# A change to a kernel

A Trainium2 kernel in raw Bass. Each change is traced through the code before it is run; then its result is given, and at the end why.

## The inputs

From the reference program:

~~~python
kernel_name = 'mk_seq_postln_d1_jaxref_r8_5dfa99'
~~~

The reference program's inputs, by name, type and shape:

~~~text
L0_attn_x: float32 [4, 1024, 128]
L0_attn_Wq: float32 [128, 128]
L0_attn_bq: float32 [128]
L0_attn_Wk: float32 [128, 128]
L0_attn_bk: float32 [128]
L0_attn_Wv: float32 [128, 128]
L0_attn_bv: float32 [128]
L0_attn_Wo: float32 [128, 128]
L0_attn_bo: float32 [128]
L0_ffn_router_prob: float32 [4, 256, 4]
L0_ffn_norm_w: float32 [128]
L0_ffn_norm_b: float32 [128]
L0_ffn_q_w: float32 [128, 128]
L0_ffn_q_b: float32 [128]
L0_ffn_k_w: float32 [128, 128]
L0_ffn_k_b: float32 [128]
L0_ffn_v_w: float32 [128, 128]
L0_ffn_v_b: float32 [128]
L0_ffn_o_w: float32 [128, 128]
L0_ffn_o_b: float32 [128]
~~~

## The kernel

This version passes the check below. Parts that the changes do not touch are left out, as marked.

~~~python
from contextlib import ExitStack
import concourse.bass as bass
from concourse import mybir
ALU = mybir.AluOpType
ACT = mybir.ActivationFunctionType
AX_X = mybir.AxisListType.X
F32 = mybir.dt.float32
BF16 = mybir.dt.bfloat16
I32 = mybir.dt.int32
P = 128
B = 4
T = 1024
D = 128
TT = T // P
EPS = 1e-5
H1 = 16
HD1 = D // H1
TOP = T // 5
HALF = TOP // 2
PAIRS = H1 // 2
H2 = 8
HD2 = D // H2
SEG = 4
K_SLOTS = (0, 1, 0, 1, 2, 0)
Q_SLOTS = (0, 0, 1, 1, 0, 2)
SLOTS = len(K_SLOTS)
ROWS = 16 * SLOTS
GUARD = 2
KR = ROWS + GUARD
VW = 32
QTS = 4
RING = 4
M_BANKS = 3
AHEAD = 2
SHIFTS = tuple(range(28, 0, -3)) + (0,)
ROUNDS = len(SHIFTS)
class Layer:
    def __init__(self, index):
        self.one = index == 1
        self.units = PAIRS if self.one else 2 * H2
        self.u0 = 0 if self.one else PAIRS
        self.qw = HALF if self.one else P
        self.nq = QTS * self.qw
        self.scale = HD1 ** -0.5 if self.one else D ** -0.5
        self.hd = HD1 if self.one else HD2
    def slot(self, u):
        return (u if self.one else u // 2) % RING
    def q0(self, u):
        return 0 if self.one else u % 2 * self.nq
L1, L2 = Layer(1), Layer(2)
BANK_STEPS = {"q", "k", "v", "norm", "round", "position", "at", "y", "xt", "q2", "k2", "v2", "ft", "fo"}
PREPARE = ([(1, "q", 0), (2, "q", 1), (3, "squares", 0), (3, "k", 0), (4, "k", 1), (4, "norm", 0), (5, "norm", 1)]
           + [(s, "round", r) for r, s in enumerate((6, 7, 8, 9, 10, 12, 13, 14, 16, 17, 18))]
           + [(19, "positions", 0), (20, "positions", 1), (21, "positions", 2), (21, "positions", 3)]
           + [(19, "v", 0), (20, "v", 1), (22, "position", 0)]
           + [(21 + s // 2, "spread", s) for s in range(SLOTS)])
BETWEEN_1 = [(2, "at", 0), (3, "at", 1), (4, "y", 0), (5, "y", 1), (6, "norm1", 0), (9, "norm2", 0), (12, "norm3", 0),
             (13, "xt", 0), (14, "xt", 1), (15, "q2", 0), (16, "q2", 1), (17, "k2", 0), (18, "k2", 1),
             (19, "v2", 0), (20, "v2", 1)]
BETWEEN_2 = [(2, "at", 0), (3, "at", 1), (4, "y", 0), (5, "y", 1), (6, "norm1", 0), (8, "norm2", 0), (10, "norm3", 0),
             (11, "xt", 0), (12, "xt", 1), (13, "q2", 0), (14, "q2", 1), (15, "k2", 0), (16, "k2", 1),
             (21, "v2", 0), (22, "v2", 1)]
FINISH = [(7, "ft", 0), (8, "ft", 1), (9, "fo", 0), (10, "fo", 1), (11, "norm4", 0), (14, "norm5", 0)]
SEL_VECTOR, SEL_VECTOR_ALONE = 6, 12
VECTOR_STEPS = {"first": 57, "loop1": 110, "last1": 58, "head2": 66, "loop2": 67, "last2": 62, "end": 1}
class Segment:
    def __init__(self, name, before, times, layer=None, after=None, prepare=False, between=False, finish=False):
        self.name, self.layer, self.next_layer = name, layer, after
        self.prepare, self.between, self.finish = prepare, between, finish
        self.units = n = layer.units if layer else 0
        self.slot_kt = (1, 4, 6, 7) if layer is L1 else (1, 5)
        self.slots = len(self.slot_kt)
        self.steps = {}
        for on, todo in ((prepare, PREPARE), (between, BETWEEN_1 if layer is L1 else BETWEEN_2), (finish, FINISH)):
            for slot, step, i in todo if on else ():
                self.steps.setdefault(slot, []).append((step, i))
        order = []
        if layer is None:
            order += [x for slot in sorted(self.steps) for x in self.steps[slot]]
            order += [("gather", 0), ("gather", 1), ("guard", 0)] if after else []
        for u in range(n):
            at = [self.steps.get(u * self.slots + j, []) for j in range(self.slots)]
            guard = [("guard", u + 1)] if self.has(u + 1) else []
            turn = [("turn", u - 1)] if u else []
            if layer.one:
                if u + AHEAD < n or after is L1:
                    order += [("gather", u + AHEAD)]
                order += at[0] + turn + guard + at[1] + ([("scatter", u - 1)] if u else []) + at[2] + at[3]
            else:
                order += at[0] + guard + turn + at[1]
        if layer:
            order += [("turn", n - 1)] + ([("scatter", n - 1)] if layer.one else [])
        uses = [x for x in order if x[0] in ("gather", "guard", "turn", "scatter")]
        self.index = {key: i for i, key in enumerate(uses)}
        steps = [x for x in order if x[0] in BANK_STEPS]
        self.step_index = {key: i for i, key in enumerate(steps)}
        self.uses, self.step_uses, self.times = len(uses), len(steps), times
        self.before_x, self.before_y = before
        self.after = self.before_x + times * len(uses), self.before_y + times * len(steps)
    def has(self, u):
        return u < self.units or self.next_layer is not None
    def layer_of(self, u):
        return self.layer if u < self.units else self.next_layer
    def unit(self, u):
        if u < self.units:
            return self.layer, self.batch, u
        if self.next_layer is self.layer:
            return self.layer, self.batch + 1, u - self.units
        return self.next_layer, 0, u - self.units
    def loads(self, u):
        n = self.units
        if self.layer.one:
            if u + 3 < n or self.next_layer is L1:
                return [u + 3]
            return [n + 2 * (u - 6)] if u >= 6 else []
        return [u + 4] if u % 2 == 0 and self.has(u + 4) else []
    def x0(self):
        return self.it * self.uses + self.before_x
    def at(self, it, batch, other=None, done=None):
        self.it, self.batch, self.other, self.done = it, batch, other, done
        return self
    def x(self, *key):
        return self.it * self.uses + (self.before_x + self.index[key])
    def y(self, *key):
        return self.it * self.step_uses + (self.before_y + self.step_index[key])
# ... lines 126 to 133 left out
    out, before = [], (0, 0)
    for name, times, what in plan:
        out.append(Segment(name, before, times, **what))
        before = out[-1].after
    return out
def run(engine, body):
    first, loop1, last1, head2, loop2, last2, end = segments()
    body(first.at(0, None, 0))
    with engine.Fori(0, B - 1) as i:
        body(loop1.at(i, i, i + 1))
    body(last1.at(0, B - 1, 0))
    body(head2.at(0, 0, 1))
    with engine.Fori(0, B - 2) as i:
        body(loop2.at(i, i + 1, i + 2, i))
    body(last2.at(0, B - 1, None, B - 2))
    body(end.at(0, None, None, B - 1))
def build(nc, t_in, out):
    ctx = ExitStack()
    with ctx:
        def sb(name, shape, dt=F32):
            return ctx.enter_context(nc.sbuf_tensor(name, shape, dt))
        def ps(name, shape, dt=F32):
            return ctx.enter_context(nc.psum_tensor(name, shape, dt))
        def sem(name):
            return ctx.enter_context(nc.semaphore(name))
        def dram(name, shape, dt):
            return nc.dram_tensor(name, shape, dt, kind="Internal").ap()
# ... lines 161 to 213 left out
        mv = sb("mv", [P, TT, 2])
        var = sb("var", [P, TT])
        rstd = sb("rstd", [P, TT])
        eps_t = sb("eps_t", [P, TT])
        power = sb("power", [P, TT])
        keys = sb("keys", [KR, RING, T], BF16)
        queries = sb("queries", [KR, RING, T], BF16)
        values = sb("values", [P, RING, TT * 2 * VW])
        sel = sb("sel", [P, 2, 2, TT, TOP], BF16)
        sel_t = sb("sel_t", [HALF, 2, 2, 2, T], BF16)
        pos_b = sb("pos_b", [HALF, 2, 2, T], BF16)
        probs = sb("probs", [P, RING, 512])
        mx2 = sb("mx_halves", [P, 2, QTS, 2])
        mx = sb("mx", [P, QTS])
        mx_rest = sb("mx_rest", [P, QTS])
        g_part = sb("g_part", [P, 2, GUARD, QTS], BF16)
        g_row = sb("g_row", [GUARD * QTS, RING, P], BF16)
        pv_sb = sb("pv_sb", [P, 2, P])
        den = sb("den", [P, QTS])
        o_sel = sb("o_sel", [HALF, QTS, HD1])
        o_rest = sb("o_rest", [HALF, QTS, HD1])
        o_part = sb("o_part", [HALF, 2, QTS, 3, HD1], BF16)
        mbank = [ps(f"mbank{i}", [P, 512]) for i in range(M_BANKS)]
        sbank = [ps(f"sbank{i}", [P, 512]) for i in range(2)]
        vbank = ps("vbank", [P, 512])
        xbank = ps("xbank", [P, 512])
        ybank = ps("ybank", [P, 512])
        xbank_b, ybank_b = xbank[:, :].bitcast(BF16), ybank[:, :].bitcast(BF16)
        w_in, w_zero = sem("weights_loaded"), sem("weights_zeroed")
        c_pool, c_vec, c_rdy = sem("constants_pool"), sem("constants_vector"), sem("constants_ready")
        xT_in, mid_in, fin_in_s = sem("xT_loaded"), sem("between_loaded"), sem("finish_loaded")
        n2_rdy, cnt_rdy, pos_rdy = sem("norms_ready"), sem("count_ready"), sem("positions_ready")
        pos_out = sem("positions_stored")
        qp_rdy, kp_rdy, qs_rdy = sem("q_parts_ready"), sem("k_parts_ready"), sem("q_slots_ready")
        k1_out, qk2_out = sem("k1_parts_stored"), sem("second_parts_stored")
        p_step, v_step = sem("pool_step"), sem("vector_step")
        kv_in = [sem(f"unit_loaded{i}") for i in range(RING)]
        pb_in = [sem(f"position_rows_loaded{i}") for i in range(2)]
        sel_v, sel_p, selt_v = sem("sel_vector"), sem("sel_pool"), sem("sel_t_ready")
        max_mm, max_red = sem("max_scores"), sem("max_reduced")
        gp_rdy, on_rdy = sem("guard_parts"), sem("outputs_normed")
        x_mm, x_read = sem("unit_bank_written"), sem("unit_bank_read")
        y_mm, y_read = sem("step_bank_written"), sem("step_bank_read")
        guard_in = [sem(f"guard_rows_loaded{i}") for i in range(RING)]
        score_mm, exp_done, pv_mm, pv_ev = sem("scores"), sem("exponentials"), sem("values_added"), sem("values_copied")
        att_out, p_var = sem("attention_stored"), sem("variance_eps")
        x1_rdy, x1_out, xh_rdy = sem("x1_ready"), sem("x1_stored"), sem("x_hat_ready")
        sd_rdy, rt_rdy = sem("variance_ready"), sem("deviation_ready")
        y_rdy, y_out = sem("output_ready"), sem("output_stored")
        p_hold, v_hold, s_hold = sem("pool_hold"), sem("vector_hold"), sem("dma_hold")
        FREE_S, FREE_M, FREE_P, FREE_V, FREE_A = 2, 2, RING, 1, 16
        def unit_no(b, L, u):
            return b * 8 + u if L.one else b * 16 + (B * 8 + u)
        def tile_no(b, L, u, kt):
            return b * (8 * TT) + (u * TT + kt) if L.one else b * (16 * TT) + ((B * 8 + u) * TT + kt)
        def half_no(b, L, u, q, c):
            h = 2 * q + c
            return b * (8 * 2 * QTS) + (u * 2 * QTS + h) if L.one else \
                b * (16 * 2 * QTS) + ((B * 8 + u) * 2 * QTS + h)
        def kv_count(b, L, u):
            return b * 64 + 32 * (u // RING + 1) if L.one else b * 96 + (B * 64 + 48 * (u // 2 // RING + 1))
        def guard_count(b, L, u):
            return b * 64 + 32 * (u // RING + 1) if L.one else b * 128 + (B * 64 + 32 * (u // RING + 1))
        def att_stored(b, L):
            return b * 16 + (FREE_A if L.one else 16 * B + FREE_A)
        def norm_no(seg, which):
            first = {"last1": 0, "head2": 2, "loop2": 4, "last2": 2 * B, "end": 2 * B + 1}[seg.name]
            if seg.name == "loop2":
                return seg.it * 3 + (first + which)
            if seg.name in ("last2", "end"):
                return first + (B - 2)
            return first + which
        def dve_tiles(seg):
            return SEL_VECTOR_ALONE if seg.layer is None else SEL_VECTOR
        def slot_read(engine, seg, u):
            if u >= 3 and ("gather", u - 2) not in seg.index:
                engine.wait_ge(x_mm, seg.x0())
            elif u >= 2 or seg.units:
                engine.wait_ge(x_mm, seg.x("gather", u - 2) + 1)
        block = ctx.enter_context(nc.Block())
        @block.sync
        def _(sp):
# ... lines 296 to 300 left out
            for i, name in enumerate(("bk", "q_b", "k_b", "norm_w", "norm_b")):
                sp.dma_start(cols[:, i:i + 1], t_in[name]).then_inc(w_in, 16)
            sp.sem_inc(att_out, FREE_A)
            sp.wait_ge(w_zero, 2)
            for e in range(SEG):
# ... lines 306 to 308 left out
            def one(dram, b):
                return dram[bass.ds(b, 1)]
            def heads16(dram, b, g):
                return one(dram, b)[:, 16 * g:16 * g + 16].rearrange("b r s t -> (b r s) t")
            def tokens(dram, b):
                return one(dram, b).rearrange("b (a p) d -> (b p) a d", p=P)
            def held(sem_, value):
                sp.wait_ge(sem_, value)
                sp.sem_inc(s_hold, 1)
            def load_unit(L, b, u):
                s, g = L.slot(u), u if L.one else u // 2
                if L.one:
                    sp.dma_start(keys[0:ROWS, s, :], heads16(k1_dram, b, g)).then_inc(kv_in[s], 16)
                    sp.dma_start(values[:, s, :], v1_all[:, g].rearrange("p a b c -> p (a b c)")).then_inc(kv_in[s], 16)
                else:
                    sp.dma_start(keys[0:ROWS, s, :], heads16(k2_dram, b, g)).then_inc(kv_in[s], 16)
                    sp.dma_start(values[:, s, 0:TT * VW], v2_all[:, g].rearrange("p a b -> p (a b)")).then_inc(kv_in[s], 16)
                    sp.dma_start(queries[0:ROWS, s, :], heads16(q2_dram, b, g)).then_inc(kv_in[s], 16)
            def load_positions(b, u):
                sp.dma_start(pos_b[:, u % 2], one(pos_dram, b)[:, 2 * u:2 * u + 2].broadcast_to([HALF, 2, T]))\
                  .then_inc(pb_in[u % 2], 16)
            def guard_rows(seg, u):
                sp.wait_ge(x_read, seg.x("guard", u) + 1)
                L, b, v = seg.unit(u)
                s, q0 = L.slot(v), L.q0(v)
                for g in range(GUARD):
                    sp.dma_start(queries[ROWS + g:ROWS + g + 1, s, q0:q0 + L.nq].rearrange("p (a b) -> p a b", a=QTS),
                                 g_row[QTS * g:QTS * g + QTS, v % RING, 0:L.qw]).then_inc(guard_in[v % RING], 16)
            def units(seg):
                L, b = seg.layer, seg.batch
                for step in UNIT_DMAS.get((seg.name, "start"), ()):
# ... lines 340 to 360 left out
            def load_xT(seg):
                sp.dma_start(xT[:, :], one(t_in["xT"], seg.other).rearrange("b d t -> (b d) t")).then_inc(xT_in, 16)
            def store_k1(seg):
                held(kp_rdy, seg.other + 1)
                for s in range(SLOTS):
                    sp.dma_start(one(k1_dram, seg.other)[:, :, s].rearrange("b d t -> (b d) t"),
                                 k_part[K_SLOTS[s]][:, :]).then_inc(k1_out, 16)
            def store_positions(seg):
                held(pos_rdy, seg.other + 1)
                sp.dma_start(one(pos_dram, seg.other).rearrange("b h t -> (b h) t"), pos_row[0:P:8, :]).then_inc(pos_out, 16)
            def prepared(seg):
                held(k1_out, seg.other * 96 + 96)
                held(y_read, seg.y("v", 1) + 1)
            def load_between(seg):
                held(att_out, att_stored(seg.other, L1) + 16)
                for dst, src in ((x_tok[:, :, :], tokens(t_in["x"], seg.other)),
                                 (att_in[:, :, :].rearrange("p t d -> p (t d)"),
                                  one(att1_dram, seg.other).rearrange("b p n -> (b p) n"))):
                    sp.dma_start(dst, src).then_inc(mid_in, 16)
            def store_x1(seg):
                held(x1_rdy, seg.other + 1)
                sp.dma_start(one(x1_dram, seg.other).rearrange("b p n -> (b p) n"),
                             x1[:, :, :].rearrange("p t d -> p (t d)")).then_inc(x1_out, 16)
            def store_q2(seg):
                held(qp_rdy, seg.other + (B + 1))
                for s in range(SLOTS):
                    sp.dma_start(one(q2_dram, seg.other)[:, :, s].rearrange("b d t -> (b d) t"),
                                 q_part[Q_SLOTS[s]][:, :]).then_inc(qk2_out, 16)
            def store_k2(seg):
                held(kp_rdy, seg.other + (B + 1))
                for s in range(SLOTS):
                    sp.dma_start(one(k2_dram, seg.other)[:, :, s].rearrange("b d t -> (b d) t"),
                                 k_part[K_SLOTS[s]][:, :]).then_inc(qk2_out, 16)
            def projected(seg):
                held(qk2_out, seg.other * 192 + 192)
                held(x1_out, seg.other * 16 + 16)
                held(y_read, seg.y("v2", 1) + 1)
            def load_finish(seg):
                held(att_out, att_stored(seg.done, L2) + 16)
                for dst, src in ((fin_in, att2_dram), (x1_in, x1_dram)):
                    sp.dma_start(dst[:, :, :].rearrange("p t d -> p (t d)"),
                                 one(src, seg.done).rearrange("b p n -> (b p) n")).then_inc(fin_in_s, 16)
            def store_output(seg):
                held(y_rdy, seg.done + 1)
                sp.dma_start(tokens(out, seg.done), y_sb[:, :, :]).then_inc(y_out, 16)
            def output_stored(seg):
                held(y_out, seg.done * 16 + 16)
            UNIT_DMAS = {("loop1", "start"): (load_xT,), ("last1", "start"): (load_between,),
# ... lines 409 to 435 left out
            sp.wait_ge(y_out, B * 16)
            sp.wait_ge(att_out, 2 * B * 16 + FREE_A)
        @block.gpsimd
        def _(pool):
# ... lines 440 to 453 left out
            def split(no, src, part, rdy):
                n = no * 3
                pool.tensor_tensor(part[0][:, :], src[:, :], ones_t[:, :], ALU.mult).then_inc(p_step, 1)
                pool.wait_ge(p_step, n + 1)
                pool.tensor_tensor(rest[:, :], src[:, :], part[0][:, :], ALU.subtract).then_inc(p_step, 1)
                pool.wait_ge(p_step, n + 2)
                pool.tensor_tensor(part[1][:, :], rest[:, :], ones_t[:, :], ALU.mult).then_inc(p_step, 1)
                pool.wait_ge(p_step, n + 3)
                pool.tensor_tensor(part[2][:, :], rest[:, :], part[1][:, :], ALU.subtract).then_inc(rdy, 1)
            def split_q(seg):
                pool.wait_ge(y_read, seg.y("q", 1) + 1)
                split(seg.other * 2, q32, q_part, qp_rdy)
            def split_k(seg):
                pool.wait_ge(y_read, seg.y("k", 1) + 1)
                pool.wait_ge(qp_rdy, seg.other + 1)
                split(seg.other * 2 + 1, k32, k_part, kp_rdy)
            def split_q2(seg):
                pool.wait_ge(y_read, seg.y("q2", 1) + 1)
                split(seg.other * 2 + 2 * B, q32, q_part, qp_rdy)
            def split_k2(seg):
                pool.wait_ge(y_read, seg.y("k2", 1) + 1)
                pool.wait_ge(qp_rdy, seg.other + (B + 1))
                split(seg.other * 2 + (2 * B + 1), k32, k_part, kp_rdy)
            def sel_tiles(seg, u):
                n, v = seg.units, seg.unit(u)[2]
                if seg.prepare and u >= n:
                    pool.wait_ge(y_read, seg.y("position", 0) + 1)
                slot_read(pool, seg, u)
                pool.sem_inc(p_hold, 1)
                for i in range(dve_tiles(seg), 16):
                    h, t = i // TT, i % TT
                    ins = pool.tensor_scalar(sel[:, v % 2, h, t, :], iota_u[:, :], pos_col[:, t, 2 * v + h:2 * v + h + 1],
                                             None, ALU.is_equal)
                ins.then_inc(sel_p, 1)
            def deviations(no):
                pool.wait_ge(sd_rdy, no + 1)
                pool.tensor_tensor(var[:, :], mv[:, :, 1], eps_t[:, :], ALU.add).then_inc(p_var, 1)
                pool.wait_ge(p_var, no + 1)
                pool.tensor_tensor(rstd[:, :], var[:, :], power[:, :], ALU.pow).then_inc(rt_rdy, 1)
            def body(seg):
                if seg.name == "first":
                    split_q(seg)
                    split_k(seg)
                    for u in range(3):
                        sel_tiles(seg, u)
                elif seg.layer is L1:
                    for u in range(L1.units):
                        if seg.prepare and u == 1:
                            split_q(seg)
                        if seg.prepare and u == 2:
                            split_k(seg)
                        if seg.between and u in (1, 2):
                            deviations(norm_no(seg, u - 1))
                        if seg.layer_of(u + 3) is L1:
                            sel_tiles(seg, u + 3)
                    if seg.between:
# ... lines 510 to 521 left out
        @block.scalar
        def _(act):
            def exps(seg, u, kt):
                L, n = seg.layer, tile_no(seg.batch, seg.layer, u, kt)
                act.wait_ge(score_mm, n + 1)
                act.wait_ge(pv_mm, n + (1 - RING + FREE_P))
                act.activation(probs[:, kt % RING, 0:L.nq], sbank[kt % 2][:, 0:L.nq], ACT.Exp,
                               scale=L.scale).then_inc(exp_done, 1)
            def copy_queries(seg, u):
                act.wait_ge(x_mm, seg.x("gather", u) + 1)
                v = seg.unit(u)[2]
                act.activation(queries[0:ROWS, v % RING, 0:L1.nq], xbank[0:ROWS, 0:L1.nq], ACT.Copy).then_inc(x_read, 1)
            def copy_values(seg, u):
                L = seg.layer
                act.wait_ge(pv_mm, tile_no(seg.batch, L, u, TT - 1) + (1 + FREE_P))
                act.activation(pv_sb[:, u % 2, 0:L.qw], vbank[:, 0:L.qw], ACT.Copy).then_inc(pv_ev, 1)
            def halves(dst, i):
                return dst[:, 512 * i:512 * i + 512]
            def step(seg, name, i):
                if name == "spread":
                    if i == 0:
                        act.wait_ge(qp_rdy, seg.other + 1)
                    to = q_slots[:, :, :, :].rearrange("p t (g h) (x d s) -> p (t g) h x d s", h=2, x=2, s=SLOTS)
                    frm = q_part[Q_SLOTS[i]][:, :].rearrange("p (a h d) -> p a h d", h=2, d=HD1)
                    for h in range(2):
                        act.activation(to[:, :, h, h, :, i], frm[:, :, h, :], ACT.Copy).then_inc(qs_rdy, 1)
                if name not in ("q", "k", "v", "norm", "at", "xt", "q2", "k2", "v2", "ft"):
                    return
                act.wait_ge(y_mm, seg.y(name, i) + 1)
                if name == "q":
                    ins = act.activation(halves(q32, i), ybank[:, :], ACT.Copy)
                elif name == "k":
                    ins = act.activation(halves(k32, i), ybank[:, :], ACT.Identity, bias=cols[:, 0:1])
                elif name == "v":
                    if seg.layer is not None and i == 0:
                        act.wait_ge(kv_in[3], kv_count(seg.batch, L1, 7))
                        act.wait_ge(kv_in[2], kv_count(seg.batch, L1, 6))
                        act.wait_ge(kv_in[1], kv_count(seg.batch, L1, 5))
                        act.wait_ge(kv_in[0], kv_count(seg.batch, L1, 4))
                    frm = ybank[:, :].rearrange("p (t g h d) -> p g t h d", g=PAIRS, h=2, d=HD1)
                    act.activation(v1_all[:, :, 4 * i:4 * i + 4, 0, 0:HD1], frm[:, :, :, 0, :], ACT.Copy)
                    ins = act.activation(v1_all[:, :, 4 * i:4 * i + 4, 1, 0:HD1], frm[:, :, :, 1, :], ACT.Copy)
                elif name == "norm":
                    ins = act.activation(halves(norms, i), ybank[:, :], ACT.Copy)
                elif name == "at":
                    ins = act.activation(halves(tr, i), ybank[:, :], ACT.Copy)
                elif name == "xt":
                    ins = act.activation(halves(tr, i), ybank[:, :], ACT.Identity, bias=cols[:, 4:5], scale=cols[:, 3:4])
# ... lines 570 to 573 left out
                elif name == "v2":
                    if seg.layer is L2 and i == 0:
                        for s in range(RING):
                            act.wait_ge(kv_in[s], kv_count(seg.batch, L2, 8 + 2 * s))
                    ins = act.activation(v2_all[:, :, 4 * i:4 * i + 4, 0:HD2],
                                         ybank[:, :].rearrange("p (t h d) -> p h t d", h=H2, d=HD2), ACT.Copy)
                elif name == "ft":
                    ins = act.activation(halves(fin_tr, i), ybank[:, :], ACT.Copy)
                ins.then_inc(y_read, 1)
            def slot(seg, n):
                for name, i in seg.steps.get(n, ()):
                    step(seg, name, i)
            def body(seg):
                L = seg.layer
                if L is None:
                    for n in sorted(seg.steps):
                        slot(seg, n)
                    if seg.prepare:
                        for u in range(AHEAD):
                            copy_queries(seg, u)
                    return
                for u in range(L.units):
                    for kt in range(TT):
                        exps(seg, u, kt)
                        if kt == 1 and u:
                            copy_values(seg, u - 1)
                        if kt == 0 and ("gather", u + AHEAD) in seg.index:
                            copy_queries(seg, u + AHEAD)
                        for j, at in enumerate(seg.slot_kt):
                            if kt == at:
                                slot(seg, u * seg.slots + j)
                copy_values(seg, L.units - 1)
            act.sem_inc(exp_done, FREE_S)
            act.sem_inc(pv_ev, FREE_V)
            act.wait_ge(c_rdy, 1)
            act.wait_ge(w_in, 16 * (7 + 4 + 5 + 2 * SEG))
            run(act, body)
        @block.vector
        def _(dve):
            STEPS = VECTOR_STEPS
            done = [0, 0]
            def own(seg, ins):
                done[1] += 1
                ins.then_inc(v_step, 1)
                dve.wait_ge(v_step, seg.it * STEPS[seg.name] + (done[0] + done[1]))
            dve.memset(ones_row[:, :], 1.0).then_inc(c_vec, 1)
            dve.memset(ones_t[:, :], 1.0).then_inc(c_vec, 1)
# ... lines 621 to 627 left out
            dve.memset(v2_all[:, :, :, HD2:HD2 + 1], 1.0).then_inc(c_vec, 1)
            dve.memset(q_slots[:, :, :, :].rearrange("p a b c -> p (a b c)").bitcast(F32), 0.0).then_inc(c_vec, 1)
            dve.wait_ge(c_pool, 8)
            dve.tensor_copy(ident_b[:, :], ident[:, :]).then_inc(c_vec, 1)
            dve.tensor_copy(iota_u[:, :], iota_i[:, :]).then_inc(c_vec, 1)
            dve.tensor_copy(iota_p[:, :], iota_pi[:, :]).then_inc(c_vec, 1)
            dve.tensor_scalar(lane[:, 1:2], lane[:, 0:1], 7, None, ALU.bitwise_and).then_inc(c_vec, 1)
            dve.wait_ge(c_vec, 14)
            for r in range(ROUNDS - 1):
                dve.tensor_scalar(digit[:, r:r + 1], lane[:, 1:2], SHIFTS[r], None, ALU.logical_shift_left).then_inc(c_vec, 1)
            dve.tensor_scalar(digit[:, ROUNDS - 1:], lane[:, 1:2], 1, None, ALU.min).then_inc(c_vec, 1)
            dve.wait_ge(c_vec, 14 + ROUNDS)
            dve.sem_inc(max_red, FREE_M)
            dve.nop().then_inc(c_rdy, 1)
            def squares(seg):
                dve.wait_ge(y_read, seg.y("q", 1) + 1)
                own(seg, dve.tensor_tensor(cum[:, :], q32[:, :], q32[:, :], ALU.mult))
                own(seg, dve.tensor_reduce(n2[:, :], cum[:, :].rearrange("p (a d) -> p a d", d=HD1), AX_X, ALU.add))
                dve.tensor_copy(n2rep[:, :, :, :].rearrange("p t h c -> p (t h) c"),
                                n2[:, :].rearrange("p (a o) -> p a o", o=1).broadcast_to([P, TT * H1, 8])).then_inc(n2_rdy, 1)
            def round_start(seg, r):
                if r == 0:
                    dve.wait_ge(y_read, seg.y("norm", 1) + 1)
                    own(seg, dve.memset(found[:, 0:1], 0))
                own(seg, dve.tensor_tensor(found[:, 1:2], found[:, 0:1], digit[:, r:r + 1], ALU.bitwise_or))
                own(seg, dve.tensor_scalar(cmp[:, :], norms[:, :], found[:, 1:2].bitcast(F32), None, ALU.is_ge,
                                           ALU.add, accum_out=count[:, 0:1]))
                dve.tensor_scalar(count_b[:, :], count[:, 0:1], TOP - 0.5, None, ALU.is_ge).then_inc(cnt_rdy, 1)
            def round_finish(seg, r):
                dve.wait_ge(y_mm, seg.y("round", r) + 1)
                dve.tensor_scalar(count[:, 1:2], ybank[:, 0:1], -1.0, float(1 << SHIFTS[r]), ALU.add, ALU.mult)\
                   .then_inc(y_read, 1)
                dve.wait_ge(y_read, seg.y("round", r) + 1)
                if r < ROUNDS - 1:
                    own(seg, dve.tensor_copy(found[:, 2:3], count[:, 1:2]))
                else:
                    own(seg, dve.tensor_scalar(found[:, 2:3], count[:, 1:2], 1.0, None, ALU.min))
                own(seg, dve.tensor_tensor(found[:, 0:1], found[:, 0:1], found[:, 2:3], ALU.bitwise_or))
            def positions(seg, part):
                limit = found[:, 0:1].bitcast(F32)
                if part == 0:
                    own(seg, dve.tensor_scalar(cmp[:, :], norms[:, :], limit, None, ALU.is_gt, ALU.add,
                                               accum_out=count[:, 0:1]))
                    own(seg, dve.tensor_scalar(count[:, 1:2], count[:, 0:1], -1.0, float(TOP), ALU.mult, ALU.add))
                    own(seg, dve.tensor_scalar(norms[:, :], norms[:, :], limit, None, ALU.is_equal))
                elif part == 1:
                    own(seg, dve.tensor_tensor_scan(cum[:, :], ones_t[:, :], norms[:, :], 0.0, ALU.mult, ALU.add))
                    own(seg, dve.scalar_tensor_tensor(norms[:, :], cum[:, :], count[:, 1:2], norms[:, :],
                                                      ALU.is_le, ALU.mult))
                elif part == 2:
                    own(seg, dve.tensor_tensor(cmp[:, :], cmp[:, :], norms[:, :], ALU.add))
                    own(seg, dve.tensor_tensor_scan(cum[:, :], ones_t[:, :], cmp[:, :], 0.0, ALU.mult, ALU.add))
                else:
                    dve.tensor_tensor(pos_row[:, :], cum[:, :], cmp[:, :], ALU.mult).then_inc(pos_rdy, 1)
            def position_columns(seg):
                dve.wait_ge(y_mm, seg.y("position", 0) + 1)
                if seg.layer is not None:
                    dve.wait_ge(sel_p, seg.batch * 8 + 8)
                dve.tensor_copy(pos_col[:, :, :], ybank_b.rearrange("p (t h c) -> p t h c", t=TT, c=8)[:, :, :, 0])\
                   .then_inc(y_read, 1)
                dve.wait_ge(y_read, seg.y("position", 0) + 1)
            def build_sel(seg, u):
                v = seg.unit(u)[2]
                slot_read(dve, seg, u)
                for i in range(dve_tiles(seg)):
                    h, t = i // TT, i % TT
                    ins = dve.tensor_scalar(sel[:, v % 2, h, t, :], iota_u[:, :], pos_col[:, t, 2 * v + h:2 * v + h + 1],
                                            None, ALU.is_equal)
                ins.then_inc(sel_v, 1)
            def build_sel_t(seg, u):
                dve.wait_ge(pb_in[u % 2], seg.batch * 64 + 16 * (u // 2 + 1))
                for h in range(2):
                    for half in range(2):
                        ins = dve.tensor_scalar(sel_t[:, u % 2, h, half, :], pos_b[:, u % 2, h, :],
                                                iota_p[0:HALF, half:half + 1], None, ALU.is_equal)
                ins.then_inc(selt_v, 1)
            def maximum(seg, u, q):
                L, b, v = seg.unit(u)
                for c in range(2):
                    dve.wait_ge(max_mm, half_no(b, L, v, q, c) + 1)
                    dve.tensor_reduce(mx2[0:L.qw, v % 2, q, c:c + 1], mbank[(2 * q + c) % M_BANKS][0:L.qw, :],
                                      AX_X, ALU.max).then_inc(max_red, 1)
            def guard_parts(seg, u):
                L, b, v = seg.unit(u)
                w = L.qw
                dve.wait_ge(max_red, half_no(b, L, v, QTS - 1, 1) + (1 + FREE_M))
                g, m = g_part[0:w, v % 2], mx[0:w, :]
                own(seg, dve.tensor_reduce(m, mx2[0:w, v % 2], AX_X, ALU.max))
                own(seg, dve.tensor_scalar(g[:, 0, :], m, -1.0, None, ALU.mult))
                own(seg, dve.scalar_tensor_tensor(mx_rest[0:w, :], m, -1.0, g[:, 0, :], ALU.mult, ALU.subtract))
                dve.tensor_copy(g[:, 1, :], mx_rest[0:w, :]).then_inc(gp_rdy, 1)
            def guard_copy(seg, u):
                L, b, v = seg.unit(u)
                dve.wait_ge(x_mm, seg.x("guard", u) + 1)
                dve.tensor_copy(g_row[:, v % RING, 0:L.qw], xbank_b[0:GUARD * QTS, 0:L.qw]).then_inc(x_read, 1)
            def norm_outputs(seg, u):
                L, w, d = seg.layer, seg.layer.qw, seg.layer.hd
                x = seg.x("turn", u) + 1
                dve.wait_ge(x_mm, x)
                turned = xbank[0:w, 0:P].rearrange("p (g r) -> p g r", r=VW)
                own(seg, dve.reciprocal(den[0:w, :], turned[:, :, d]))
                share = den[0:w, :].rearrange("p (g o) -> p g o", o=1).broadcast_to([w, QTS, d])
                if not L.one:
                    t0, c0 = QTS * (u % 2), HD2 * (u // 2)
                    if u == 0:
                        dve.wait_ge(att_out, att_stored(seg.batch, L2))
                    dve.tensor_tensor(att[:, t0:t0 + QTS, c0:c0 + HD2], turned[:, :, 0:d], share, ALU.mult).then_inc(x_read, 1)
                    return
                dve.tensor_tensor(o_sel[:, :, :], turned[:, :, 0:d], share, ALU.mult).then_inc(x_read, 1)
                dve.wait_ge(x_read, x)
                parts = o_part[:, u % 2]
                own(seg, dve.tensor_copy(parts[:, :, 0, :], o_sel[:, :, :]))
                own(seg, dve.tensor_tensor(o_rest[:, :, :], o_sel[:, :, :], parts[:, :, 0, :], ALU.subtract))
                own(seg, dve.tensor_copy(parts[:, :, 1, :], o_rest[:, :, :]))
                dve.tensor_tensor(parts[:, :, 2, :], o_rest[:, :, :], parts[:, :, 1, :], ALU.subtract).then_inc(on_rdy, 1)
            def sum_scattered(seg, u):
                dve.wait_ge(x_mm, seg.x("scatter", u) + 1)
                if u == 0:
                    dve.wait_ge(att_out, att_stored(seg.batch, L1))
                x = xbank[:, 0:TT * 2 * 3 * HD1].rearrange("p (t h s d) -> p t h d s", t=TT, h=2, s=3)
                dve.tensor_reduce(att[:, :, 16 * u:16 * u + 8], x[:, :, 0], AX_X, ALU.add)
                dve.tensor_reduce(att[:, :, 16 * u + 8:16 * u + 16], x[:, :, 1], AX_X, ALU.add).then_inc(x_read, 1)
            def statistics(seg, src):
                for t in range(TT):
                    ins = dve.bn_stats(stats[:, t, :], src[:, t, :])
                own(seg, ins)
                dve.sem_inc(v_hold, 1)
                for t in range(TT):
                    ins = dve.bn_aggr(mv[:, t, :], stats[:, t, :])
                ins.then_inc(sd_rdy, 1)
            def normalise(no, src, dst, rdy):
                dve.wait_ge(rt_rdy, no + 1)
                for t in range(TT):
                    ins = dve.tensor_scalar(dst[:, t, :], src[:, t, :], mv[:, t, 0:1], rstd[:, t:t + 1],
                                            ALU.subtract, ALU.mult)
                ins.then_inc(rdy, 1)
            def start(seg, name, i):
# ... lines 765 to 780 left out
            def finish(seg, name, i):
# ... lines 782 to 796 left out
                elif name == "fo":
                    dve.wait_ge(fin_in_s, seg.done * 32 + 32)
                    dve.wait_ge(y_mm, seg.y("fo", i) + 1)
                    dve.scalar_tensor_tensor(fin_in[:, t0:t0 + 4, :].rearrange("p t d -> p (t d)"),
                                             x1_in[:, t0:t0 + 4, :].rearrange("p t d -> p (t d)"), 2.0, ybank[:, :],
                                             ALU.mult, ALU.add).then_inc(y_read, 1)
                    dve.wait_ge(y_read, seg.y("fo", i) + 1)
            def slot(seg, n, between=()):
                for name, i in seg.steps.get(n, ()):
                    start(seg, name, i)
                for work in between:
                    work()
                for name, i in seg.steps.get(n, ()):
                    finish(seg, name, i)
# ... lines 811 to 861 left out
            def body(seg):
                if seg.layer is L1:
                    first_layer(seg)
                elif seg.layer is L2:
                    second_layer(seg)
                elif seg.prepare:
# ... lines 868 to 876 left out
        def _(pe):
            def with_row(dst, lhsT, rhs, bias):
                pe.matmul(dst, lhsT, rhs, start=True, stop=False)
                return pe.matmul(dst, ones_row[:, :], bias, start=False, stop=True)
            def tile(bank, t, w=P):
                return bank[:, t * w:t * w + w]
            def unit_bank(seg, *key):
                if seg.before_x + seg.index[key]:
                    pe.wait_ge(x_read, seg.x(*key))
            def step_bank(seg, *key):
                if seg.before_y + seg.step_index[key]:
                    pe.wait_ge(y_read, seg.y(*key))
            def gather(seg, u):
                unit_bank(seg, "gather", u)
                _, b, v = seg.unit(u)
                if v == 0:
                    pe.wait_ge(qs_rdy, b * 12 + 12)
                pe.wait_ge(sel_v, b * 8 + (v + 1))
                pe.wait_ge(sel_p, b * 8 + (v + 1))
                for h in range(2):
                    for t in range(TT):
                        ins = pe.matmul(xbank[0:ROWS, h * TOP:h * TOP + TOP], q_slots[:, t, 2 * v + h, :],
                                        sel[:, v % 2, h, t, :], start=(t == 0), stop=(t == TT - 1))
                ins.then_inc(x_mm, 1)
            def max_scores(seg, u, q, halves=(0, 1)):
                L, b, v = seg.unit(u)
                s = L.slot(v)
                if q == 0 and 0 in halves:
                    pe.wait_ge(kv_in[s], kv_count(b, L, v))
                    if L.one:
                        pe.wait_ge(x_read, seg.x("gather", u) + 1)
                c0 = L.q0(v) + q * L.qw
                for c in halves:
                    back = 2 if 2 * q + c < 2 else M_BANKS
                    pe.wait_ge(max_red, half_no(b, L, v, q, c) + (1 - back + FREE_M))
                    pe.matmul(mbank[(2 * q + c) % M_BANKS][0:L.qw, :], queries[0:ROWS, s, c0:c0 + L.qw],
                              keys[0:ROWS, s, c * 512:c * 512 + 512], start=True, stop=True).then_inc(max_mm, 1)
            def turn_guard(seg, u):
                L, b, v = seg.unit(u)
                w = L.qw
                unit_bank(seg, "guard", u)
                pe.wait_ge(gp_rdy, unit_no(b, L, v) + 1)
                pe.transpose(xbank_b[0:GUARD * QTS, 0:w], g_part[0:w, v % 2].rearrange("p a b -> p (a b)"),
                             ident_b[0:w, 0:w]).then_inc(x_mm, 1)
            def scores(seg, u, kt):
                L, b = seg.layer, seg.batch
                s, q0 = L.slot(u), L.q0(u)
                if kt == 0:
                    pe.wait_ge(guard_in[u % RING], guard_count(b, L, u))
                pe.wait_ge(exp_done, tile_no(b, L, u, kt) + (1 - 2 + FREE_S))
                pe.matmul(sbank[kt % 2][:, 0:L.nq], keys[:, s, kt * P:kt * P + P],
                          queries[:, s, q0:q0 + L.nq], start=True, stop=True).then_inc(score_mm, 1)
            def add_values(seg, u, kt):
                L, b = seg.layer, seg.batch
                pe.wait_ge(exp_done, tile_no(b, L, u, kt) + (1 + FREE_S))
                if kt == 0:
                    pe.wait_ge(pv_ev, unit_no(b, L, u) + FREE_V)
                s, w = L.slot(u), L.qw
                for g in range(QTS):
                    c = (kt * 2 + g // 2) * VW if L.one else kt * VW
                    ins = pe.matmul(vbank[VW * g:VW * g + VW, 0:w], values[:, s, c:c + VW],
                                    probs[:, kt % RING, g * w:g * w + w], start=(kt == 0), stop=(kt == TT - 1))
                ins.then_inc(pv_mm, 1)
            def values_behind(seg, u, kt):
                if u or kt >= 2:
                    add_values(seg, u if kt >= 2 else u - 1, (kt - 2) % TT)
            def turn_outputs(seg, u):
                L, w = seg.layer, seg.layer.qw
                unit_bank(seg, "turn", u)
                pe.wait_ge(pv_ev, unit_no(seg.batch, L, u) + (1 + FREE_V))
                pe.transpose(xbank[0:w, 0:P], pv_sb[:, u % 2, 0:w], ident[:, :]).then_inc(x_mm, 1)
            def scatter(seg, u):
# ... lines 949 to 1017 left out
            def slot(seg, n):
                for name, i in seg.steps.get(n, ()):
                    step(seg, name, i)
            def first_units(seg):
                for u in range(AHEAD):
                    gather(seg, u)
                for q in range(QTS):
                    max_scores(seg, 0, q)
                turn_guard(seg, 0)
                for q in range(QTS - 1):
                    max_scores(seg, 1, q)
# ... lines 1029 to 1073 left out
            def body(seg):
                if seg.layer is L1:
                    first_layer(seg)
                elif seg.layer is L2:
                    second_layer(seg)
                else:
                    for n in sorted(seg.steps):
                        slot(seg, n)
                    if seg.prepare:
                        first_units(seg)
# ... lines 1084 to 1087 left out
_TURNED = {"WqT": "L0_attn_Wq", "WkT": "L0_attn_Wk", "WvT": "L0_attn_Wv", "WoT": "L0_attn_Wo",
           "q_wT": "L0_ffn_q_w", "k_wT": "L0_ffn_k_w", "v_wT": "L0_ffn_v_w", "o_wT": "L0_ffn_o_w"}
_ROWS = {"bq": "L0_attn_bq", "bv": "L0_attn_bv", "bo": "L0_attn_bo", "v_b": "L0_ffn_v_b", "o_b": "L0_ffn_o_b"}
_COLS = {"bk": "L0_attn_bk", "q_b": "L0_ffn_q_b", "k_b": "L0_ffn_k_b", "norm_w": "L0_ffn_norm_w",
         "norm_b": "L0_ffn_norm_b"}
def kernel(**inputs):
# ... lines 1094 to 1103 left out
    for name, a in given.items():
        a = _np.ascontiguousarray(a)
        arrays[f"in_{name}"] = a
        t_in[name] = nc.dram_tensor(f"in_{name}", a.shape, F32, kind="ExternalInput").ap()
    out = nc.dram_tensor("out", (B, T, D), F32, kind="ExternalOutput").ap()
# ... lines 1109 to 1112 left out
~~~

## The check

Each version is built for the chip and then run in the instruction-level simulator with its race detector on. The run must end, and the outputs must be finite and agree with the reference within bounds. A version can fail by a data race, a semaphore race, a deadlock, NaN or inf, wrong values, a read of memory that it has not written, or a refusal by the build. The simulator fills memory that was never written with NaN and refuses most reads of bytes that still belong to an earlier tile.

## Change 1, to the kernel above

~~~diff
--- before.py
+++ after.py
@@ -61,8 +61,8 @@
              (11, "xt", 0), (12, "xt", 1), (13, "q2", 0), (14, "q2", 1), (15, "k2", 0), (16, "k2", 1),
              (21, "v2", 0), (22, "v2", 1)]
 FINISH = [(7, "ft", 0), (8, "ft", 1), (9, "fo", 0), (10, "fo", 1), (11, "norm4", 0), (14, "norm5", 0)]
-SEL_VECTOR, SEL_VECTOR_ALONE = 6, 12
-VECTOR_STEPS = {"first": 57, "loop1": 110, "last1": 58, "head2": 66, "loop2": 67, "last2": 62, "end": 1}
+SEL_VECTOR, SEL_VECTOR_ALONE = 4, 12
+VECTOR_STEPS = {"first": 56, "loop1": 94, "last1": 42, "head2": 50, "loop2": 51, "last2": 47, "end": 1}
 class Segment:
     def __init__(self, name, before, times, layer=None, after=None, prepare=False, between=False, finish=False):
         self.name, self.layer, self.next_layer = name, layer, after
@@ -223,9 +223,10 @@
         sel_t = sb("sel_t", [HALF, 2, 2, 2, T], BF16)
         pos_b = sb("pos_b", [HALF, 2, 2, T], BF16)
         probs = sb("probs", [P, RING, 512])
+        max_sb = sb("max_sb", [P, 2, 512], BF16)
+        max_out = sb("max_out", [P, 512], BF16)
         mx2 = sb("mx_halves", [P, 2, QTS, 2])
         mx = sb("mx", [P, QTS])
-        mx_rest = sb("mx_rest", [P, QTS])
         g_part = sb("g_part", [P, 2, GUARD, QTS], BF16)
         g_row = sb("g_row", [GUARD * QTS, RING, P], BF16)
         pv_sb = sb("pv_sb", [P, 2, P])
@@ -251,6 +252,7 @@
         pb_in = [sem(f"position_rows_loaded{i}") for i in range(2)]
         sel_v, sel_p, selt_v = sem("sel_vector"), sem("sel_pool"), sem("sel_t_ready")
         max_mm, max_red = sem("max_scores"), sem("max_reduced")
+        max_cp, copy_red = sem("max_copied"), sem("max_copy_reduced")
         gp_rdy, on_rdy = sem("guard_parts"), sem("outputs_normed")
         x_mm, x_read = sem("unit_bank_written"), sem("unit_bank_read")
         y_mm, y_read = sem("step_bank_written"), sem("step_bank_read")
@@ -261,7 +263,7 @@
         sd_rdy, rt_rdy = sem("variance_ready"), sem("deviation_ready")
         y_rdy, y_out = sem("output_ready"), sem("output_stored")
         p_hold, v_hold, s_hold = sem("pool_hold"), sem("vector_hold"), sem("dma_hold")
-        FREE_S, FREE_M, FREE_P, FREE_V, FREE_A = 2, 2, RING, 1, 16
+        FREE_S, FREE_C, FREE_P, FREE_V, FREE_A = 2, 2, RING, 1, 16
         def unit_no(b, L, u):
             return b * 8 + u if L.one else b * 16 + (B * 8 + u)
         def tile_no(b, L, u, kt):
@@ -270,6 +272,12 @@
             h = 2 * q + c
             return b * (8 * 2 * QTS) + (u * 2 * QTS + h) if L.one else \
                 b * (16 * 2 * QTS) + ((B * 8 + u) * 2 * QTS + h)
+        def copied(L, q):
+            return L.one and q % 2 == 1
+        def freed(b, L, u, q, c):
+            if L.one:
+                return b * 32 + (u * 4 + q // 2 * 2 + c + 1)
+            return b * 128 + (B * 32 + u * 8 + 2 * q + c + 1)
         def kv_count(b, L, u):
             return b * 64 + 32 * (u // RING + 1) if L.one else b * 96 + (B * 64 + 48 * (u // 2 // RING + 1))
         def guard_count(b, L, u):
@@ -531,6 +539,14 @@
                 act.wait_ge(x_mm, seg.x("gather", u) + 1)
                 v = seg.unit(u)[2]
                 act.activation(queries[0:ROWS, v % RING, 0:L1.nq], xbank[0:ROWS, 0:L1.nq], ACT.Copy).then_inc(x_read, 1)
+            def copy_maxima(seg, u, q):
+                L, b, v = seg.unit(u)
+                for c in range(2):
+                    n = freed(b, L, v, q, c)
+                    act.wait_ge(max_mm, half_no(b, L, v, q, c) + 1)
+                    act.wait_ge(copy_red, n + (FREE_C - 2))
+                    act.activation(max_sb[0:L.qw, c, :], mbank[(2 * q + c) % M_BANKS][0:L.qw, :], ACT.Copy)\
+                       .then_inc(max_cp, 1)
             def copy_values(seg, u):
                 L = seg.layer
                 act.wait_ge(pv_mm, tile_no(seg.batch, L, u, TT - 1) + (1 + FREE_P))
@@ -591,10 +607,16 @@
                     if seg.prepare:
                         for u in range(AHEAD):
                             copy_queries(seg, u)
+                        for u, q in ((0, 1), (0, 3), (1, 1)):
+                            copy_maxima(seg, u, q)
                     return
                 for u in range(L.units):
                     for kt in range(TT):
                         exps(seg, u, kt)
+                        if L.one and kt == 0 and seg.layer_of(u + 1) is L1:
+                            copy_maxima(seg, u + 1, 3)
+                        if L.one and kt == 4 and seg.layer_of(u + AHEAD) is L1:
+                            copy_maxima(seg, u + AHEAD, 1)
                         if kt == 1 and u:
                             copy_values(seg, u - 1)
                         if kt == 0 and ("gather", u + AHEAD) in seg.index:
@@ -605,6 +627,7 @@
                 copy_values(seg, L.units - 1)
             act.sem_inc(exp_done, FREE_S)
             act.sem_inc(pv_ev, FREE_V)
+            act.sem_inc(copy_red, FREE_C)
             act.wait_ge(c_rdy, 1)
             act.wait_ge(w_in, 16 * (7 + 4 + 5 + 2 * SEG))
             run(act, body)
@@ -637,7 +660,6 @@
                 dve.tensor_scalar(digit[:, r:r + 1], lane[:, 1:2], SHIFTS[r], None, ALU.logical_shift_left).then_inc(c_vec, 1)
             dve.tensor_scalar(digit[:, ROUNDS - 1:], lane[:, 1:2], 1, None, ALU.min).then_inc(c_vec, 1)
             dve.wait_ge(c_vec, 14 + ROUNDS)
-            dve.sem_inc(max_red, FREE_M)
             dve.nop().then_inc(c_rdy, 1)
             def squares(seg):
                 dve.wait_ge(y_read, seg.y("q", 1) + 1)
@@ -704,18 +726,26 @@
             def maximum(seg, u, q):
                 L, b, v = seg.unit(u)
                 for c in range(2):
-                    dve.wait_ge(max_mm, half_no(b, L, v, q, c) + 1)
-                    dve.tensor_reduce(mx2[0:L.qw, v % 2, q, c:c + 1], mbank[(2 * q + c) % M_BANKS][0:L.qw, :],
-                                      AX_X, ALU.max).then_inc(max_red, 1)
+                    to = mx2[0:L.qw, v % 2, q, c:c + 1]
+                    if copied(L, q):
+                        dve.wait_ge(max_cp, freed(b, L, v, q, c))
+                        dve.tensor_scalar(max_out[0:L.qw, :], max_sb[0:L.qw, c, :], 1.0, None, ALU.mult, ALU.max,
+                                          accum_out=to).then_inc(copy_red, 1)
+                    else:
+                        dve.wait_ge(max_mm, half_no(b, L, v, q, c) + 1)
+                        dve.tensor_reduce(to, mbank[(2 * q + c) % M_BANKS][0:L.qw, :], AX_X, ALU.max).then_inc(max_red, 1)
             def guard_parts(seg, u):
                 L, b, v = seg.unit(u)
                 w = L.qw
-                dve.wait_ge(max_red, half_no(b, L, v, QTS - 1, 1) + (1 + FREE_M))
+                if L.one:
+                    dve.wait_ge(max_red, freed(b, L, v, QTS - 2, 1))
+                    dve.wait_ge(copy_red, freed(b, L, v, QTS - 1, 1) + FREE_C)
+                else:
+                    dve.wait_ge(max_red, freed(b, L, v, QTS - 1, 1))
                 g, m = g_part[0:w, v % 2], mx[0:w, :]
                 own(seg, dve.tensor_reduce(m, mx2[0:w, v % 2], AX_X, ALU.max))
                 own(seg, dve.tensor_scalar(g[:, 0, :], m, -1.0, None, ALU.mult))
-                own(seg, dve.scalar_tensor_tensor(mx_rest[0:w, :], m, -1.0, g[:, 0, :], ALU.mult, ALU.subtract))
-                dve.tensor_copy(g[:, 1, :], mx_rest[0:w, :]).then_inc(gp_rdy, 1)
+                dve.scalar_tensor_tensor(g[:, 1, :], m, -1.0, g[:, 0, :], ALU.mult, ALU.subtract).then_inc(gp_rdy, 1)
             def guard_copy(seg, u):
                 L, b, v = seg.unit(u)
                 dve.wait_ge(x_mm, seg.x("guard", u) + 1)
@@ -737,8 +767,8 @@
                 dve.wait_ge(x_read, x)
                 parts = o_part[:, u % 2]
                 own(seg, dve.tensor_copy(parts[:, :, 0, :], o_sel[:, :, :]))
-                own(seg, dve.tensor_tensor(o_rest[:, :, :], o_sel[:, :, :], parts[:, :, 0, :], ALU.subtract))
-                own(seg, dve.tensor_copy(parts[:, :, 1, :], o_rest[:, :, :]))
+                dve.tensor_tensor(o_rest[:, :, :], o_sel[:, :, :], parts[:, :, 0, :], ALU.subtract)
+                own(seg, dve.tensor_tensor(parts[:, :, 1, :], o_sel[:, :, :], parts[:, :, 0, :], ALU.subtract))
                 dve.tensor_tensor(parts[:, :, 2, :], o_rest[:, :, :], parts[:, :, 1, :], ALU.subtract).then_inc(on_rdy, 1)
             def sum_scattered(seg, u):
                 dve.wait_ge(x_mm, seg.x("scatter", u) + 1)
@@ -898,6 +928,17 @@
                         ins = pe.matmul(xbank[0:ROWS, h * TOP:h * TOP + TOP], q_slots[:, t, 2 * v + h, :],
                                         sel[:, v % 2, h, t, :], start=(t == 0), stop=(t == TT - 1))
                 ins.then_inc(x_mm, 1)
+            def bank_emptied(seg, L, b, v, h):
+                if h >= M_BANKS:
+                    h -= M_BANKS
+                elif v or seg.units:
+                    if v == 0 and seg.name == "last1":
+                        L, b, v = L1, B, 0
+                    v, h = v - 1, (6, 7, 5)[h]
+                else:
+                    return
+                q, c = h // 2, h % 2
+                pe.wait_ge(max_cp if copied(L, q) else max_red, freed(b, L, v, q, c))
             def max_scores(seg, u, q, halves=(0, 1)):
                 L, b, v = seg.unit(u)
                 s = L.slot(v)
@@ -907,8 +948,7 @@
                         pe.wait_ge(x_read, seg.x("gather", u) + 1)
                 c0 = L.q0(v) + q * L.qw
                 for c in halves:
-                    back = 2 if 2 * q + c < 2 else M_BANKS
-                    pe.wait_ge(max_red, half_no(b, L, v, q, c) + (1 - back + FREE_M))
+                    bank_emptied(seg, L, b, v, 2 * q + c)
                     pe.matmul(mbank[(2 * q + c) % M_BANKS][0:L.qw, :], queries[0:ROWS, s, c0:c0 + L.qw],
                               keys[0:ROWS, s, c * 512:c * 512 + 512], start=True, stop=True).then_inc(max_mm, 1)
             def turn_guard(seg, u):
~~~

### Trace

1. The diff, in order.
 - `SEL_VECTOR` 6 to 4; six `VECTOR_STEPS` values lowered.
 - `max_sb` [P,2,512] and `max_out` [P,512] added in BF16; `mx_rest` removed.
 - Semaphores `max_cp` and `copy_red` added; `FREE_M` becomes `FREE_C`; helpers `copied` and `freed` added.
 - ScalarE: `copy_maxima` added, three calls in the prelude, two call sites per L1 unit, `sem_inc(copy_red, 2)`.
 - VectorE: the `max_red` credit removed; `maximum` split into two paths; `guard_parts` has new waits and one instruction fewer; `norm_outputs` changes one subtraction and one wait.
 - TensorE: `bank_emptied` replaces the `max_red` wait of `max_scores` on banks `mbank0..2`.

2. Do the step constants match? `own` is called 2 times instead of 3 in `guard_parts`, and 3 instead of 4 in the L1 part of `norm_outputs`. First: one guard, 57-1=56. Loop1: 8 guards and 8 turns, 110-16=94. Last1: guards for units 1..7 and the next layer's unit 0, plus 8 turns, 58-16=42. Head2 and loop2: 16 guards, 50 and 51. Last2: guards 1..15, 62-15=47. All agree.

3. Selection tiles: VectorE takes i=0..3 and GpSimd `range(4, 16)`; alone it is 0..11 and 12..15. Both use `dve_tiles`, so together they cover 16 tiles. `ins` is always bound.

4. Space: the growth is 2048+1024-16 = 3056 bytes per partition. Many allocations are in left-out lines, so no total can be formed.

5. `freed` numbers. L1 with b=0, u=0: q=0 gives 1,2 and q=2 gives 3,4 on `max_red`; q=1 gives 1,2 and q=3 gives 3,4 on `max_cp`. Unit 7 of batch 3 ends at 96+28+4=128. L2 starts at B*32+1=129 on `max_red`, which has received exactly 128 L1 increments. Each L2 unit adds 8, each batch 128. The counts are continuous with the FREE credit gone, and the visible credit on `max_red` was removed with it.

6. Bank reuse. Half h uses bank h%3: 0,1,2,0,1,2,0,1. For h>=3 the previous user is h-3. For h=0,1,2 of the next unit it is 6,7,5 of the previous one, as the tuple says. Unit 0 of `first` returns without a wait for h<3, rightly.
 - Unit 1, h=0: previous h=6, q=3, copied, so `max_cp` >= 3. Correct.
 - Unit 1, h=2: previous h=5, `max_red` >= 4. Correct.
 - Unit 1, h=5: previous h=2, `max_cp` >= 4+1=5. Correct.
 - Batch 1, unit 0, h=0: v=-1 gives 32-4+2+0+1=31 on `max_cp`, batch 0's half 6 of unit 7.
 - The change of layer in `last1`: L becomes L1, b=B, v=-1; h=1 gives 128-4+2+1+1=128 on `max_cp`, the last copy. Without the special case the copied test would use L2, so it is needed and present.
 - L2, b=1, v=0, h=0: 128+128-8+6+1=255 on `max_red`, half 6 of unit 15 in batch 0. Correct.
 Would L1's own unit 0 in `last1` be misled by that case? The prelude issues unit 0 in full and q=0..2 of unit 1, so the steady state should leave only q=3 of unit 1 for the following segment; the calling lines are in part left out.

7. Can two engines meet in one bank? The Trainium skill's PSUM page makes simultaneous access by two engines to one bank and quadrant an error. Each half has one reader, ScalarE or VectorE, and it waits `max_mm` >= half_no+1; TensorE waits on that reader's completion increment before it refills. Two readers at once are on different halves whose banks cannot coincide, since a bank is refilled only after its previous reader. Closed by `bank_emptied`.

8. `max_sb` reuse: the copy numbered n waits `copy_red` >= n, that is 2 credits plus n-2 reductions, which frees the same c index. Copy 1 passes on the credits. VectorE waits `max_cp` >= n and reads the same 102 partitions by 512 that were written. `max_out` is written only by VectorE and never read.
 Is `copy_red` a semaphore race, having increments from two engines? ScalarE's credit precedes its first copy in its stream; that copy's `max_cp` precedes VectorE's first `copy_red`. The increments are ordered by that chain.

9. `guard_parts`: unit 0 waits `max_red` >= 4 and `copy_red` >= 4+2, which cover all eight `mx2` entries including the accumulator outputs. In the residual, `m` and `g[:,0]` were each followed by an `own` wait, so the reads are ordered. The bf16 output is the rounding the removed copy made.

10. `norm_outputs`: `o_rest` has lost its own wait. `parts[1]` no longer reads it, recomputing from `o_sel`. `parts[2]` reads `o_rest` after the wait on the following instruction's increment. The Trainium skill's VectorE page warns that the drain alone leaves a same-engine read stale; here one instruction intervenes and its semaphore is awaited, on an engine whose queue the PSUM page calls strict FIFO. Closed.

11. Values: the copied maximum is rounded to bf16, but it serves as a shift added to every score of a query; the denominator is formed under the same shift, so the ratio is unchanged. `tensor_scalar` with `ALU.max` and `accum_out` follows the form of the `count` instruction, its accumulator FP32. The Trainium skill does not say how a max accumulator is seeded; even a seed of zero would leave a usable shift unless the scores were all far below zero.

12. Can ScalarE's new waits close a cycle? Prelude: copies (0,1), (0,3), (1,1) follow `copy_queries` 0 and 1, and `first_units` issues exactly those halves in that order. Copy (1,1) needs reductions 3 and 4, which are (0,3), due for guard 0.
 Loop, u=0: after `exps(0,0)`, copy (1,3) needs n=7, reduction 5, which is (1,1,0). At kt=4, copy (2,1) needs reductions of (1,3), due for guard 1. u=7 of loop1 copies unit 8 q=3 and unit 9 q=1 in batch+1; `last1` stops at (7,3). The set matches the prelude state.
 Trouble would come if TensorE issued q=3 of u+1 behind `turn_outputs(u-1)`, since `copy_values(u-1)` stands at kt=1 behind the copy, or q=1 of u+2 behind `scores(u,7)`, which needs `exps(u,5)`. That interleaving is left out. Eight halves over eight tiles, q=3 first, would put these at kt 0-1 and 4-5, fitting the chosen sites, but the lines are not shown.

13. Weighing: counts, bank waits and buffers close. The riskiest new access is ScalarE's read of `mbank`, closed by `max_mm` before and `max_cp` in `bank_emptied` after. What remains is the unseen TensorE and VectorE order (deadlock) and the unseen SBUF total. The forecast is a pass, with deadlock the likeliest alternative.

Verdict before the run: it passes the check (chance of passing: 77 in 100).

### Result

The version failed with a data race.

~~~text
RaceCondition: Single-core race (core 0)
WRITE(max_out) without proper synchronization with prior op WRITE(max_out) which is DVE instruction #143, but this WRITE is only synchronized with DVE instructions through #141.
Prior Instruction I-4251 : DVE TensorScalarPtr wait:S[max_copied]>=1 out=[dt.bfloat16@max_out_set:[[512, 102], [1, 512]], dt.float32@mx_halves_set+2:[[16, 102], [1, 1]]] in=[dt.bfloat16@max_sb_set:[[1024, 102], [1, 512]], 1] op0=AluOpType.mult reverse0=False op1=AluOpType.max reverse1=False apply_transpose=False is_tensor_scalar_addr=False is_scalar_tensor_tensor=False is_tensor_tensor_scan=False negate_second_output=False  update:S[max_copy_reduced]++1
Current Instruction I-4253 : DVE TensorScalarPtr wait:S[max_copied]>=2 out=[dt.bfloat16@max_out_set:[[512, 102], [1, 512]], dt.float32@mx_halves_set+3:[[16, 102], [1, 1]]] in=[dt.bfloat16@max_sb_set+512:[[1024, 102], [1, 512]], 1] op0=AluOpType.mult reverse0=False op1=AluOpType.max reverse1=False apply_transpose=False is_tensor_scalar_addr=False is_scalar_tensor_tensor=False is_tensor_tensor_scan=False negate_second_output=False  update:S[max_copy_reduced]++1
~~~

## Trying a fix

The message names two VectorE reductions of unit 0, q=1: c=0 waits `max_copied` >= 1 and c=1 waits >= 2. Both write all of `max_out[0:L.qw, :]`. The earlier write is DVE #143, and the later one is ordered only through #141. Copy 2 waits `copy_red` >= 2, which ScalarE's two credits satisfy, so `max_cp` >= 2 does not imply that reduction 1 has finished. In general copy n waits for reduction n-2, while one `max_out` needs n-1. Step 8 dismissed the buffer because nothing reads it; two unordered writes still race. The change's unindexed `max_out` set this off. A repair must give each write a destination whose last use is ordered. `max_sb[:, c]` already has that chain, so the product can go back in place, without another wait or buffer. `o_rest` and `mx` have later awaited instructions between uses.

~~~diff
--- before.py
+++ after.py
@@ -225,5 +225,4 @@
         probs = sb("probs", [P, RING, 512])
         max_sb = sb("max_sb", [P, 2, 512], BF16)
-        max_out = sb("max_out", [P, 512], BF16)
         mx2 = sb("mx_halves", [P, 2, QTS, 2])
         mx = sb("mx", [P, QTS])
@@ -730,5 +729,5 @@
                     if copied(L, q):
                         dve.wait_ge(max_cp, freed(b, L, v, q, c))
-                        dve.tensor_scalar(max_out[0:L.qw, :], max_sb[0:L.qw, c, :], 1.0, None, ALU.mult, ALU.max,
+                        dve.tensor_scalar(max_sb[0:L.qw, c, :], max_sb[0:L.qw, c, :], 1.0, None, ALU.mult, ALU.max,
                                           accum_out=to).then_inc(copy_red, 1)
                     else:
~~~

Reduction n waits for copy n, and copy n waits for reduction n-2, the previous user of the same c index. Reads and writes of each `max_sb` half are therefore ordered. Input and output coincide exactly and multiplication by 1.0 keeps the bf16 values, as the in-place `norms` instruction already shows the form. No count changes and 1024 bytes per partition are saved. A deadlock in the left-out TensorE order, or a later race hidden by this early stop, remains the main risk. Chance of passing: 82 in 100.

The patched version passed the check.

The pass confirms that the in-place write removes the reported race and that no other fault trips the check; the patched version was not run on a chip. It cures the fault, adds no wait, gives up no overlap and keeps the ScalarE copies. The forecast's "the in-place `norms` instruction already shows the form" holds only for matching input and output: that instruction has no `accum_out`. No other printed place needs mending.

## Why change 1 failed

The deciding rule, applied in the message to VectorE, is that two writes of the same bytes on that engine need a wait or an explicit drain between them even with no reader.

Before the change nothing here could break it: `maximum` used `tensor_reduce` for every half, whose only output is its own element of `mx2`. The accumulator form brought a full-width elementwise output with it, and that output was given one buffer for both values of c.

On a chip this pair should do no harm (not run): no printed line reads `max_out`, so the order of its writes cannot reach a result. Only the checker objects.

The trace in hindsight. Step 8 went wrong: "`max_out` is written only by VectorE and never read." Having no reader and one writing engine was taken as closing the buffer, and write against write was never tested, though the step had counted the two credits. The printed code also shows same-engine ordering being made explicit, through `own` and the `x_read` wait after `o_sel`.

Step 13's "counts, bank waits and buffers close" therefore overreached. Step 10 stands: the wait on the following instruction's increment also covers the earlier write of `o_rest` in the same in-order queue, and the patched version keeps those lines.

The recounted step constants, `freed` values and 3056-byte growth hold for the failing version. The deadlock left open in step 12 did not appear in the patched version, which keeps the ScalarE copy schedule.

To carry over. When an instruction that only needs its accumulator is given a throwaway output, check that two successive trips writing it are joined by a completion wait, or that each trip has its own bytes and each reuse of them is ordered; this race detector rejects the pair even on one engine with no reader.
